# A change to a kernel

A Trainium2 kernel in raw Bass. Each change is traced through the code before it is run; then its result is given, and at the end why.

## The inputs

From the reference program:

~~~python
kernel_name = 'mk_seq_postln_d1_jaxref_r4_6c9aba'
~~~

The reference program's inputs, by name, type and shape:

~~~text
L0_attn_x: float32 [1, 4096, 256]
L0_attn_Wq: float32 [256, 256]
L0_attn_bq: float32 [256]
L0_attn_Wk: float32 [256, 64]
L0_attn_bk: float32 [64]
L0_attn_Wv: float32 [256, 64]
L0_attn_bv: float32 [64]
L0_attn_Wo: float32 [256, 256]
L0_attn_bo: float32 [256]
L0_ffn_W_r: float32 [256, 256]
L0_ffn_W_k: float32 [256, 256]
L0_ffn_W_v: float32 [256, 256]
L0_ffn_mu_r: float32 [256]
L0_ffn_mu_k: float32 [256]
~~~

## The kernel

This version passes the check below. Parts that the changes do not touch are left out, as marked.

~~~python
from contextlib import ExitStack
import concourse.bass as bass
from concourse import mybir
F32 = mybir.dt.float32
BF16 = mybir.dt.bfloat16
ALU = mybir.AluOpType
ACT = mybir.ActivationFunctionType
AX_X = mybir.AxisListType.X
P = 128
HEADS = 16
GROUPS = 4
HPG = HEADS // GROUPS
WINDOW = 128
BLK = 128
SUB = 32
NSUB = BLK // SUB
TILE_KEYS = WINDOW + SUB
SB_BLKS = 4
SB = SB_BLKS * BLK
NTILE = GROUPS * NSUB
TPB = 3
NMAXB = -(-NTILE // TPB)
NSCORE = 2 * GROUPS
PARTS = 3
MPARTS = 2
Q_RUNS = (3, 2, 1)
K_PART = (0, 0, 0, 1, 1, 2)
NREP = sum(Q_RUNS)
VCOL = 32
MASKED = -1e30
X_BO = 3
X_ROWS = 5
THREE_BANKS = (1, 2, 3)
EPS = 1e-5
def attention_channel_mix(nc, x_nat, x_feat, w_first, w_rest, out):
    S, D = out.shape[1], out.shape[2]
    DH = D // HEADS
    DKV = GROUPS * DH
    DC = D // P
    NBLK = S // BLK
    NSB = S // SB
    QCH = D // P
    NCH = QCH + 1
    ROWS = NREP * DH
    SCALE = float(DH) ** -0.5
    assert 2 * DKV == P and ROWS == 96 and NBLK % SB_BLKS == 0 and NSB % 2 == 0
    N_COLS = NCH + 2 * DC
    MU_COL = NCH
    assert QCH * 2 == HPG and GROUPS * SUB == BLK
    out_blk = out.rearrange("b (t p) d -> (b t) p d", p=BLK)
    q_dram = nc.dram_tensor("q_parts", [2, SB_BLKS, QCH, PARTS, P, BLK], BF16, kind="Internal").ap()
    k_dram = nc.dram_tensor("k_parts", [PARTS, DKV, S], BF16, kind="Internal").ap()
    HEAD = 2
    SPILLS = 16 * PARTS * QCH
    FEWER = SPILLS - 16 * QCH * (SB_BLKS - HEAD)
    K_STACKS = 16 * NREP
    Q_STACKS = 16 * len(Q_RUNS)
    WINDOW_OPS = 4
    MAX_IN = 16 * MPARTS
    with ExitStack() as ctx:
        def sb(name, shape, dt=F32):
            return ctx.enter_context(nc.sbuf_tensor(name, shape, dt))
        def bank(name, dt=F32):
            return ctx.enter_context(nc.psum_tensor(name, [P, 512], dt))
        def sem(name):
            return ctx.enter_context(nc.semaphore(name))
# ... lines 67 to 100 left out
        y1 = sb("y1", [P, D])
        stats1 = sb("stats1", [P, 6])
        mv1 = sb("mv1", [P, 2])
        var1 = sb("var1", [P, 1])
        rstd1 = sb("rstd1", [P, 1])
        shift1 = sb("shift1", [P, 1])
        x2 = sb("x2", [P, X_ROWS, D])
        x2_t = sb("x2_t", [P, DC, 1 + SB])
        diff = sb("diff", [P, DC, BLK])
# ... lines 110 to 114 left out
        y2 = [sb(f"y2_{i}", [P, D]) for i in range(2)]
        stats2 = sb("stats2", [P, 6])
        mv2 = [sb(f"mv2_{i}", [P, 2]) for i in range(2)]
        var2 = [sb(f"var2_{i}", [P, 1]) for i in range(2)]
        rstd2 = [sb(f"rstd2_{i}", [P, 1]) for i in range(2)]
        shift2 = [sb(f"shift2_{i}", [P, 1]) for i in range(2)]
        out_t = sb("out_t", [P, 2, D])
# ... lines 122 to 174 left out
        s_att_t = sem("s_att_t")
        s_atr = sem("s_atr")
        s_recip = sem("s_recip")
        s_att = sem("s_att")
        s_ctr = sem("s_ctr")
        s_att_c = sem("s_att_c")
        s_wo_ps = sem("s_wo_ps")
        s_y1 = sem("s_y1")
        s_ln1 = sem("s_ln1")
        s_rstd1 = sem("s_rstd1")
        s_shift1 = sem("s_shift1")
        s_x2 = sem("s_x2")
        s_x2tr = sem("s_x2tr")
        s_x2t = sem("s_x2t")
        s_x2p = sem("s_x2p")
        s_diff = sem("s_diff")
        s_mix = sem("s_mix")
        s_r = sem("s_r")
        s_k = sem("s_k")
        s_tanh = sem("s_tanh")
        s_relu = sem("s_relu")
        s_act_k = sem("s_act_k")
        s_v = sem("s_v")
        s_gated = sem("s_gated")
        s_y2 = sem("s_y2")
        s_ln2 = sem("s_ln2")
        s_rstd2 = sem("s_rstd2")
        s_shift2 = sem("s_shift2")
        s_out = sem("s_out")
        s_store = [sem("s_store0"), sem("s_store1")]
        def later(t, n):
            return not isinstance(t, int) or t >= n
        def at(j, par, d):
            return (j + d) % SB_BLKS, par ^ ((j + d) // SB_BLKS & 1)
        head = slice(0, HEAD * BLK)
        def cols(s):
            return slice(HEAD * BLK if s == 0 else 0, SB)
        def sliding(par, j, g, n):
            src = ks[0:ROWS, par, g:g + n, j * BLK:j * BLK + TILE_KEYS]
            (lanes, rows), (g_step, _), (k_step, _) = src.ap
            return bass.AP(src.tensor, src.offset,
                           [[lanes, rows], [g_step, n], [k_step * SUB, NSUB], [k_step, TILE_KEYS]])
        def head_bank(m):
            return (gen0, gen1, av_ps)[m]
        def loaded(s, par):
            return s * 8 + 16 - 8 * par
        def scored(t, i):
            if isinstance(t, int) and t == 0:
                return i // 2 + 1
            return t * NSCORE - NSCORE // 2 + i + 1
        def max_bank(t, j, i):
            if j in THREE_BANKS and later(t, 2):
                return (max_ps[0], max_ps[1], proj_ps)[i % 3]
            return max_ps[i % 2]
        LAST = NBLK - 1
        FIN = NBLK - 4
        def value_bank(u):
            return proj_ps if u == LAST else av_ps
        def r_bank(u):
            return max_ps[1] if u >= FIN else gen0
        def k_bank(u):
            return max_ps[0] if u >= FIN else gen0
        block = ctx.enter_context(nc.Block())
        def run(eng, start, step, finish):
            def superblock(s, par, left=2):
                for j in range(SB_BLKS if left else SB_BLKS - 2):
                    step(s, j, par, project=left > 0, coming=left > 1, maxima=left > 0 or j < SB_BLKS - 1,
                         scores=True)
            start()
            superblock(0, 0)
            for s in range(1, NSB - 3):
                superblock(s, s % 2)
            for left in (2, 1, 0):
                superblock(NSB - 1 - left, (NSB - 1 - left) % 2, left)
            finish()
        def behind(t, j, scores, n):
            return later(t, n) and (scores or j - n < SB_BLKS)
        @block.sync
        def _(sp):
            def load_x(s, par):
                if later(s, 2):
                    sp.wait_ge(s_proj, (s - 1) * NCH)
                    sp.nop(nofuse=True)
                sp.dma_start(x_t[:, par, :, cols(s)], x_feat[s][:, :, cols(s)]).then_inc(s_xt[par], 16)
            def load_rows(s, par):
                if later(s, 2):
                    sp.wait_ge(s_xbo, (s - 1) * SB_BLKS)
                    sp.nop(nofuse=True)
                sp.dma_start(x_in[:, par], x_nat[s]).then_inc(s_x[par], 16)
            def spill_q(s, par, m):
                sp.wait_ge(s_lo, s * NCH + m + 2)
                sp.nop(nofuse=True)
                if s == 0:
                    for j in range(HEAD, SB_BLKS):
                        sp.dma_start(q_dram[0, j, m].rearrange("a p t -> p a t"),
                                     parts[:, 1 + m, :, j * BLK:(j + 1) * BLK]).then_inc(s_spill_q, 16)
                else:
                    for a in range(PARTS):
                        sp.dma_start(q_dram[par, :, m, a].rearrange("j p t -> p j t"),
                                     parts[:, 1 + m, a, :].rearrange("p (j t) -> p j t", t=BLK)).then_inc(s_spill_q, 16)
            def spill_k(s):
                sp.wait_ge(s_lo, s * NCH + 1)
                sp.nop(nofuse=True)
                c = cols(s)
                sp.dma_start(k_dram[:, :, bass.ds(s * SB + c.start, SB - c.start)].rearrange("a p t -> p a t"),
                             parts[0:DKV, 0, :, c]).then_inc(s_spill_k, 16)
            def stack_k(s, par):
                sp.wait_ge(s_spill_k, s * 16 + 16)
                if later(s, 2):
                    sp.wait_ge(s_score, scored(s * SB_BLKS - SB_BLKS - 1, NSCORE - 1))
                sp.nop(nofuse=True)
                for r in range(NREP):
                    src = k_dram[K_PART[r]].rearrange("(g d) t -> d g t", d=DH)
                    if not later(s, 1):
                        sp.dma_start(ks[r * DH:(r + 1) * DH, par, :, WINDOW + HEAD * BLK:], src[:, :, HEAD * BLK:SB]).then_inc(s_stack_k, 16)
                    else:
                        sp.dma_start(ks[r * DH:(r + 1) * DH, par],
                                     src[:, :, bass.ds(s * SB - WINDOW, WINDOW + SB)]).then_inc(s_stack_k, 16)
            def stack_q(s, par, blocks, done):
                sp.wait_ge(s_spill_q, s * SPILLS + SPILLS - FEWER)
                if later(s, 2):
                    sp.wait_ge(s_score, scored(s * SB_BLKS - SB_BLKS - 1, NSCORE - 1))
                for i, n in enumerate(Q_RUNS):
                    row = sum(Q_RUNS[:i]) * DH
                    sp.dma_start(qs[row:row + n * DH, par, blocks].rearrange("r j (m x) g t -> r (j m) (x g t)", m=QCH),
                                 q_dram[par, blocks, :, 0:n].rearrange("j m a (d y) t -> (a d) (j m) (y t)", d=DH)
                                 ).then_inc(done, 16)
            def head_spill_k():
                sp.wait_ge(h_lo, 1)
                sp.nop(nofuse=True)
                sp.dma_start(k_dram[:, :, head].rearrange("a p t -> p a t"), parts[0:DKV, 0, :, head]).then_inc(h_spill_k, 16)
            def head_spill_q(m):
                sp.wait_ge(h_lo, m + 2)
                sp.nop(nofuse=True)
                for j in range(HEAD):
                    sp.dma_start(q_dram[0, j, m].rearrange("a p t -> p a t"),
                                 parts[:, 1 + m, :, j * BLK:(j + 1) * BLK]).then_inc(h_spill_q, 16)
            def head_stack_k():
                sp.wait_ge(h_spill_k, 16)
                sp.nop(nofuse=True)
                for r in range(NREP // 2):
                    sp.dma_start(ks[r * DH:(r + 1) * DH, 0, :, WINDOW:WINDOW + HEAD * BLK],
                                 k_dram[K_PART[r], :, head].rearrange("(g d) t -> d g t", d=DH)).then_inc(h_stack_k, 16)
            def max_in(t, j, par):
                sp.wait_ge(s_maxrow, t + 1)
                sp.nop(nofuse=True)
                for a in range(MPARTS):
                    sp.dma_start(qs[ROWS + a:ROWS + a + 1, par, j].rearrange("a h g t -> a (h g t)"),
                                 max_rows[a::MPARTS, j % 2]).then_inc(s_maxin, 16)
            def store(t, buf):
                sp.wait_ge(s_out, t + 1)
                sp.nop(nofuse=True)
                sp.dma_start(out_blk[t], out_t[:, buf]).then_inc(s_store[buf], 16)
            def load_head():
                sp.dma_start(x_t[:, 0, :, head], x_feat[0][:, :, head]).then_inc(h_x, 16)
            def start():
                load_head()
                load_x(0, 0)
                load_x(1, 1)
                sp.dma_start(rest_w[:, :], w_rest).then_inc(s_restw, 16)
                head_spill_k()
                head_spill_q(0)
                head_spill_q(1)
# ... lines 338 to 380 left out
            def finish():
                store(LAST - 6, 1)
                max_in(LAST, 3, 1)
                store(LAST - 5, 0)
                store(LAST - 4, 1)
                store(LAST - 3, 0)
                store(LAST - 2, 1)
                store(LAST - 1, 0)
                store(LAST, 1)
                for buf in range(2):
                    sp.wait_ge(s_store[buf], 16 * (NBLK // 2) + 1)
                    sp.nop(nofuse=True)
            run(sp, start, step, finish)
        @block.gpsimd
        def _(pool):
            def x_plus_bo(u):
                s, par, j = u // SB_BLKS, u // SB_BLKS % 2, u % SB_BLKS
                if u >= X_BO:
                    pool.wait_ge(s_y1, u - X_BO + 1)
                if u == 0:
                    pool.wait_ge(s_restw, 16)
                if j == 0:
                    pool.wait_ge(s_x[par], loaded(s, par))
                nc.gpsimd.tensor_tensor(x_bo[:, u % X_BO], x_in[:, par, j], bo_b, ALU.add).then_inc(s_xbo, 1)
            def low_part(s, m):
                pool.wait_ge(s_mid, s * NCH + m + 1)
                c = cols(s)
                nc.gpsimd.tensor_tensor(parts[:, m, 2, c], rest[:, m, c], parts[:, m, 1, c], ALU.subtract).then_inc(s_lo, 1)
            def head_low(m):
                pool.wait_ge(h_mid, m + 1)
                nc.gpsimd.tensor_tensor(parts[:, m, 2, head], rest[:, m, head], parts[:, m, 1, head], ALU.subtract).then_inc(h_lo, 1)
            def mask(t, i, buf):
                pool.wait_ge(s_exp, scored(t, i))
                pool.nop(nofuse=True)
                v = probs[:, buf, i].rearrange("p (h q) -> p h q", q=BLK)
                sign = 1 if i % 2 else -1
                nc.gpsimd.affine_select(out=v, in_=v, compare_op=ALU.is_ge if i % 2 else ALU.is_gt, fill=0.0,
                                        base=0, pattern=[[0, HPG], [sign, BLK]],
                                        channel_multiplier=-sign).then_inc(s_prob, 1)
            def rstd(u, var, mv, out_, shift, ready, done, shifted):
                pool.wait_ge(ready, u * 3 + 3)
                nc.gpsimd.tensor_tensor(out_[:, :], var[:, :], minus_half[:, :], ALU.pow).then_inc(done, 1)
                pool.wait_ge(done, u + 1)
                nc.gpsimd.tensor_scalar(shift[:, :], mv[:, 0:1], out_[:, 0:1], -1.0, ALU.mult,
                                        ALU.mult).then_inc(shifted, 1)
            def first_rstd(u):
                rstd(u, var1, mv1, rstd1, shift1, s_ln1, s_rstd1, s_shift1)
            def second_rstd(u):
                b = u % 2
                rstd(u, var2[b], mv2[b], rstd2[b], shift2[b], s_ln2, s_rstd2, s_shift2)
            def difference(u):
                pool.wait_ge(s_x2t, u + 1)
                if u:
                    pool.wait_ge(s_mix, u * 4)
                if u and u % SB_BLKS == 0:
                    pool.wait_ge(s_x2p, u // SB_BLKS)
                k0 = u % SB_BLKS * BLK
                nc.gpsimd.tensor_tensor(diff[:, :, :], x2_t[:, :, k0 + 1:k0 + 1 + BLK], x2_t[:, :, k0:k0 + BLK],
                                        ALU.subtract).then_inc(s_diff, 1)
            def constants():
                nc.gpsimd.memset(minus_half[:, :], -0.5).then_inc(s_const, 1)
                nc.gpsimd.memset(ident[:, :], 0.0).then_inc(s_const, 1)
                nc.gpsimd.memset(edge_f[:, :, :], 0.0).then_inc(s_const, 1)
                pool.wait_ge(s_const, 3)
                nc.gpsimd.affine_select(out=ident[:, :], in_=ident[:, :], compare_op=ALU.not_equal, fill=1.0, base=0,
                                        pattern=[[-1, P]], channel_multiplier=1).then_inc(s_ident, 1)
                pool.wait_ge(s_ident, 1)
                nc.gpsimd.affine_select(out=edge_f[ROWS:P, 0], in_=edge_f[ROWS:P, 0], compare_op=ALU.is_gt, fill=MASKED,
                                        base=0, pattern=[[1, SUB]], channel_multiplier=-1).then_inc(s_const, 1)
                nc.gpsimd.affine_select(out=edge_f[ROWS:P, 1], in_=edge_f[ROWS:P, 1], compare_op=ALU.is_ge, fill=MASKED,
                                        base=0, pattern=[[-1, SUB]], channel_multiplier=1).then_inc(s_const, 1)
                pool.wait_ge(s_const, 5)
                nc.gpsimd.memset(first_f[:, :, :], 0.0).then_inc(s_const, 1)
                pool.wait_ge(s_const, 6)
                nc.gpsimd.affine_select(out=first_f[:, :, :], in_=first_f[:, :, :], compare_op=ALU.is_ge, fill=MASKED,
                                        base=-WINDOW, pattern=[[SUB, NSUB], [1, TILE_KEYS]],
                                        channel_multiplier=0).then_inc(s_const, 1)
            def ones(par):
                if par:
                    pool.wait_ge(s_lo, NCH)
                else:
                    pool.wait_ge(h_lo, NCH)
                nc.gpsimd.memset(ks[ROWS:P, par], 1.0).then_inc(s_ones, 1)
                pool.wait_ge(s_ones, par + 1)
            def start():
                constants()
                head_low(0)
                head_low(1)
                head_low(2)
                ones(0)
                low_part(0, 0)
                low_part(0, 1)
                low_part(0, 2)
                ones(1)
                low_part(1, 0)
# ... lines 476 to 513 left out
            def finish():
                difference(LAST - 4)
                first_rstd(LAST - 3)
                mask(LAST - 1, 1, 0)
                mask(LAST - 1, 2, 0)
                x_plus_bo(LAST - 1)
                difference(LAST - 3)
                mask(LAST - 1, 0, 0)
                mask(LAST - 1, 5, 0)
# ... lines 523 to 528 left out
                mask(LAST, 1, LAST % 2)
                mask(LAST, 2, LAST % 2)
                second_rstd(LAST - 5)
                mask(LAST, 3, LAST % 2)
                mask(LAST, 4, LAST % 2)
                difference(LAST - 2)
                mask(LAST, 5, LAST % 2)
                mask(LAST, 6, LAST % 2)
                mask(LAST, 7, LAST % 2)
                second_rstd(LAST - 4)
                first_rstd(LAST - 1)
                x_plus_bo(LAST)
                difference(LAST - 1)
                second_rstd(LAST - 3)
                first_rstd(LAST)
                difference(LAST)
                second_rstd(LAST - 2)
                second_rstd(LAST - 1)
                second_rstd(LAST)
            run(pool, start, step, finish)
        @block.scalar
        def _(act):
            def high_part(s, m, ps=None):
                act.wait_ge(s_proj, s * NCH + m + 1)
                if later(s, 1):
                    if m:
                        act.wait_ge(s_spill_q, s * SPILLS - FEWER)
                        if s == 1:
                            act.wait_ge(h_spill_q, 16 * QCH * HEAD)
                    else:
                        act.wait_ge(s_spill_k, s * 16)
                        if s == 1:
# ... lines 561 to 569 left out
            def middle_part(s, m):
                act.wait_ge(s_rest, s * NCH + m + 1)
                c = cols(s)
                nc.scalar.copy(parts[:, m, 1, c], rest[:, m, c]).then_inc(s_mid, 1)
            def head_high(m):
                if m == 0:
                    act.wait_ge(s_first, 16)
                act.wait_ge(h_proj, m + 1)
                nc.scalar.activation(parts[:, m, 0, head], head_bank(m)[:, head], ACT.Identity,
                                     bias=small_cols[:, m:m + 1]).then_inc(h_hi, 1)
                if m == 0:
                    nc.scalar.activation(kv_proj[:, head], head_bank(m)[:, head], ACT.Identity,
                                         bias=small_cols[:, 0:1]).then_inc(h_pcp, 1)
            def head_middle(m):
                act.wait_ge(h_rest, m + 1)
                nc.scalar.copy(parts[:, m, 1, head], rest[:, m, head]).then_inc(h_mid, 1)
            def exps(t, i, buf):
                act.wait_ge(s_score, scored(t, i))
                if i <= 1 and later(t, 2):
                    act.wait_ge(s_av, t - 1)
                nc.scalar.activation(probs[:, buf, i], score_ps[i % 2][:, :], ACT.Exp, scale=SCALE).then_inc(s_exp, 1)
            def window_copy(t, s, j, par, half):
                if half == 0:
                    if t == 0:
                        act.wait_ge(s_zero, 1)
                        act.wait_ge(h_stack_k, K_STACKS)
                    elif t == HEAD or j == 0:
                        act.wait_ge(s_stack_k, s * K_STACKS + K_STACKS)
                    if later(t, 2):
                        act.wait_ge(s_maxsc, (t - 1) * NMAXB)
                g, n = GROUPS // WINDOW_OPS * half, GROUPS // WINDOW_OPS
                nc.scalar.copy(windows[0:ROWS, j % 2, g:g + n], sliding(par, j, g, n)).then_inc(s_window, 1)
            def att_t_copy(u):
                act.wait_ge(s_av, u + 1)
                nc.scalar.copy(att_t[:, :], value_bank(u)[:, :]).then_inc(s_att_t, 1)
            def att_c_copy(u):
                act.wait_ge(s_ctr, u + 1)
                nc.scalar.copy(att_c[:, :, :],
                               value_bank(u)[:, 0:D].rearrange("p (c q) -> p c q", q=BLK)).then_inc(s_att_c, 1)
            def first_norm(u):
                act.wait_ge(s_shift1, u + 1)
                if u >= X_ROWS:
                    act.wait_ge(s_x2tr, u - X_ROWS + 1)
                    act.wait_ge(s_y2, u - X_ROWS + 1)
                nc.scalar.activation(x2[:, u % X_ROWS], y1[:, :], ACT.Identity, bias=shift1[:, 0:1],
                                     scale=rstd1[:, 0:1]).then_inc(s_x2, 1)
            def x2_t_copy(u):
                act.wait_ge(s_x2tr, u + 1)
                if u >= SB_BLKS:
                    act.wait_ge(s_mix, (u - 2) * 4)
                k0 = 1 + u % SB_BLKS * BLK
                nc.scalar.copy(x2_t[:, :, k0:k0 + BLK],
                               gen1[:, 0:DC * BLK].rearrange("p (c q) -> p c q", q=BLK)).then_inc(s_x2t, 1)
            def tanh(u):
                act.wait_ge(s_r, u + 1)
                if u >= FIN:
                    act.wait_ge(s_gated, u - 1)
                nc.scalar.activation(tanh_r[u % 2][:, :], r_bank(u)[:, 0:D], ACT.Tanh, scale=0.5).then_inc(s_tanh, 1)
            def relu(u):
                if u > LAST - 5:
                    act.wait_ge(s_act_k, u)
                act.wait_ge(s_k, u + 1)
                nc.scalar.activation(relu_k[:, :, :], k_bank(u)[:, 0:DC * BLK].rearrange("p (c q) -> p c q", q=BLK),
                                     ACT.Relu).then_inc(s_relu, 1)
            def square(u):
                if u > LAST - 5:
                    act.wait_ge(s_v, u)
                act.wait_ge(s_relu, u + 1)
                nc.scalar.activation(act_k[:, :, :], relu_k[:, :, :], ACT.Square).then_inc(s_act_k, 1)
            def second_norm(u):
                act.wait_ge(s_shift2, u + 1)
                if u >= 2:
                    act.wait_ge(s_store[u % 2], 16 * (u // 2) + 1)
                nc.scalar.activation(out_t[:, u % 2], y2[u % 2][:, :], ACT.Identity, bias=shift2[u % 2][:, 0:1],
                                     scale=rstd2[u % 2][:, 0:1]).then_inc(s_out, 1)
            def head_stack_k():
                act.wait_ge(h_spill_k, 16)
                for r in range(NREP // 2, NREP):
                    act.dma_start(ks[r * DH:(r + 1) * DH, 0, :, WINDOW:WINDOW + HEAD * BLK],
                                  k_dram[K_PART[r], :, head].rearrange("(g d) t -> d g t", d=DH)).then_inc(h_stack_k, 16)
            def head_stack_q():
                act.wait_ge(h_spill_q, 16 * QCH * HEAD)
                for i, n in enumerate(Q_RUNS):
                    row = sum(Q_RUNS[:i]) * DH
                    act.dma_start(qs[row:row + n * DH, 0, 0:HEAD].rearrange("r j (m x) g t -> r (j m) (x g t)", m=QCH),
                                  q_dram[0, 0:HEAD, :, 0:n].rearrange("j m a (d y) t -> (a d) (j m) (y t)", d=DH)
                                  ).then_inc(h_stack_q, 16)
            def first_rows():
                act.dma_start(x_in[:, 0], x_nat[0]).then_inc(s_x[0], 16)
            def loads():
                act.dma_start(first[:, :], w_first).then_inc(s_first, 16)
                act.wait_ge(s_const, 1)
                nc.scalar.activation(warm[:, :], minus_half[:, :], ACT.Exp)
# ... lines 663 to 749 left out
            def finish():
                second_norm(LAST - 6)
                exps(LAST - 1, 0, 0)
                exps(LAST - 1, 1, 0)
                first_norm(LAST - 3)
                att_t_copy(LAST - 2)
                exps(LAST - 1, 2, 0)
# ... lines 757 to 769 left out
                relu(LAST - 3)
                first_norm(LAST - 2)
                square(LAST - 3)
                att_t_copy(LAST - 1)
                exps(LAST, 3, LAST % 2)
                exps(LAST, 4, LAST % 2)
                x2_t_copy(LAST - 2)
                second_norm(LAST - 5)
                exps(LAST, 5, LAST % 2)
                att_c_copy(LAST - 1)
                exps(LAST, 6, LAST % 2)
                tanh(LAST - 3)
                exps(LAST, 7, LAST % 2)
                att_t_copy(LAST)
                first_norm(LAST - 1)
                x2_t_copy(LAST - 1)
                relu(LAST - 2)
                att_c_copy(LAST)
                square(LAST - 2)
                relu(LAST - 1)
                second_norm(LAST - 4)
                tanh(LAST - 2)
                first_norm(LAST)
                square(LAST - 1)
                x2_t_copy(LAST)
                second_norm(LAST - 3)
                tanh(LAST - 1)
                second_norm(LAST - 2)
                relu(LAST)
                square(LAST)
                tanh(LAST)
                second_norm(LAST - 1)
                second_norm(LAST)
            run(act, start, step, finish)
        @block.vector
        def _(dve):
            def rest_part(s, m, ps=None):
                dve.wait_ge(s_hi, s * NCH + m + 1)
                if m == 0:
                    dve.wait_ge(s_pcp, s + 1)
                if later(s, 1):
                    dve.wait_ge(s_lo, s * NCH - NCH + m + 1)
                c = cols(s)
                nc.vector.scalar_tensor_tensor(out=rest[:, m, c], in0=(ps or proj_ps)[:, c],
                                               scalar=small_cols[:, m:m + 1], in1=parts[:, m, 0, c],
                                               op0=ALU.add, op1=ALU.subtract).then_inc(s_rest, 1)
            def head_rest(m):
                dve.wait_ge(h_hi, m + 1)
                if m == 0:
                    dve.wait_ge(h_pcp, 1)
                nc.vector.scalar_tensor_tensor(out=rest[:, m, head], in0=head_bank(m)[:, head],
                                               scalar=small_cols[:, m:m + 1], in1=parts[:, m, 0, head],
                                               op0=ALU.add, op1=ALU.subtract).then_inc(h_rest, 1)
            def val_copy(s, par):
                dve.wait_ge(s_vtr, s + 1)
                if later(s, 2):
                    dve.wait_ge(s_av, s * SB_BLKS - 3)
                nc.vector.tensor_copy(vals[:, par, :, :, 0:DH],
                                      proj_ps[:, 0:SB].rearrange("p (j x g d) -> p j x g d", x=2, g=GROUPS, d=DH)[:, :, 1]
                                      ).then_inc(s_val, 1)
            def tile_q(t, s, j, par):
                if t == 0:
                    dve.wait_ge(h_stack_q, Q_STACKS)
                elif j == 0:
                    dve.wait_ge(s_stack0, s * Q_STACKS)
                elif j == (HEAD if s == 0 else 1):
                    dve.wait_ge(s_stack, s * Q_STACKS + Q_STACKS)
                nc.vector.tensor_copy(q_tiles[0:ROWS, j % 2].rearrange("r n (h q) -> r n h q", q=SUB),
                                      qs[0:ROWS, par, j].rearrange("r h g (n q) -> r (g n) h q", q=SUB)
                                      ).then_inc(s_tiles, 1)
            def tile_max(t, j, i):
                n = min(TPB, NTILE - TPB * i)
                dve.wait_ge(s_maxsc, t * NMAXB + i + 1)
                nc.vector.tensor_reduce(neg_max[:, TPB * i:TPB * i + n],
                                        max_bank(t, j, i)[:, 0:n * TILE_KEYS].rearrange("p (n k) -> p n k", k=TILE_KEYS),
                                        AX_X, ALU.max, negate=True).then_inc(s_max, 1)
            def turn_max(t, j):
                dve.wait_ge(s_max, t * NMAXB + NMAXB)
                nc.vector.tensor_copy(max_parts[:, :, 0], neg_max[:, :]).then_inc(s_mx, 1)
                dve.wait_ge(s_mx, t * 2 + 1)
                nc.vector.tensor_tensor(max_parts[:, :, 1], neg_max[:, :], max_parts[:, :, 0], ALU.subtract).then_inc(s_mx, 1)
                dve.wait_ge(s_mx, t * 2 + 2)
                if later(t, 2):
                    dve.wait_ge(s_maxin, t * MAX_IN - MAX_IN)
                nc.vector.transpose(max_rows[:, j % 2], max_parts[:, :, :].rearrange("p n a -> p (n a)")).then_inc(s_maxrow, 1)
            def moments(u, y, y_done, stats, mv, var, done):
                dve.wait_ge(y_done, u + 1)
                nc.vector.bn_stats(stats[:, :], y[:, :]).then_inc(done, 1)
                dve.wait_ge(done, u * 3 + 1)
                dve.nop(nofuse=True)
                nc.vector.bn_aggr(mv[:, :], stats[:, :]).then_inc(done, 1)
                dve.wait_ge(done, u * 3 + 2)
                nc.vector.tensor_scalar(var[:, :], mv[:, 1:2], EPS, None, ALU.add).then_inc(done, 1)
            def token_before(u):
                if u and u % SB_BLKS == 0:
                    dve.wait_ge(s_x2t, u)
                    nc.vector.tensor_copy(x2_t[:, :, 0:1], x2_t[:, :, SB:SB + 1]).then_inc(s_x2p, 1)
            def mixed(u, w):
                dve.wait_ge(s_diff, u + 1)
                if u:
                    dve.wait_ge(s_k if w else s_r, u)
                k0 = u % SB_BLKS * BLK
                for c in range(DC):
                    nc.vector.scalar_tensor_tensor(
                        out=mix[:, w, c], in0=diff[:, c],
                        scalar=small_cols[:, MU_COL + w * DC + c:MU_COL + w * DC + c + 1],
                        in1=x2_t[:, c, k0:k0 + BLK], op0=ALU.mult, op1=ALU.add).then_inc(s_mix, 1)
            def gate(u):
                dve.wait_ge(s_v, u + 1)
                dve.wait_ge(s_tanh, u + 1)
                nc.vector.scalar_tensor_tensor(out=gated[:, :], in0=tanh_r[u % 2][:, :], scalar=1.0,
                                               in1=gen0[:, 0:D], op0=ALU.add, op1=ALU.mult).then_inc(s_gated, 1)
            def second_residual(u):
                dve.wait_ge(s_gated, u + 1)
                dve.wait_ge(s_x2, u + 1)
                if u >= 2:
                    dve.wait_ge(s_out, u - 1)
                nc.vector.scalar_tensor_tensor(out=y2[u % 2][:, :], in0=gated[:, :], scalar=0.5,
                                               in1=x2[:, u % X_ROWS], op0=ALU.mult, op1=ALU.add).then_inc(s_y2, 1)
                moments(u, y2[u % 2], s_y2, stats2, mv2[u % 2], var2[u % 2], s_ln2)
            def normalise(u):
                dve.wait_ge(s_atr, u + 1)
                acc = value_bank(u)[:, :].rearrange("p (h g v) -> p h g v", h=HPG, v=VCOL)
                rc = recip[:, :].rearrange("p (h g v) -> p h g v", h=HPG, v=1)
                nc.vector.reciprocal(rc, acc[:, :, :, DH:DH + 1]).then_inc(s_recip, 1)
                dve.wait_ge(s_recip, u + 1)
                if u:
                    dve.wait_ge(s_ctr, u)
                nc.vector.tensor_tensor(att[:, :].rearrange("p (g h v) -> p h g v", g=GROUPS, v=DH),
                                        acc[:, :, :, 0:DH], rc.to_broadcast([P, HPG, GROUPS, DH]),
                                        ALU.mult).then_inc(s_att, 1)
            def first_residual(u):
                dve.wait_ge(s_wo_ps, u + 1)
                dve.wait_ge(s_xbo, u + 1)
                if u:
                    dve.wait_ge(s_x2, u)
                nc.vector.tensor_tensor(y1[:, :], gen1[:, 0:D], x_bo[:, u % X_BO],
                                        ALU.add).then_inc(s_y1, 1)
                moments(u, y1, s_y1, stats1, mv1, var1, s_ln1)
            def constants():
                nc.vector.memset(idle_rows[:, :], 0.0).then_inc(s_idle, 1)
                nc.vector.memset(windows[ROWS:P].rearrange("r b g n k -> r (b g n) k")[:, :, SUB:WINDOW], 0.0).then_inc(s_masks, 1)
                nc.vector.memset(ks[0:ROWS, 0, :, 0:WINDOW], 0.0).then_inc(s_zero, 1)
                dve.wait_ge(s_ident, 1)
                nc.vector.tensor_copy(ident_b[:, :], ident[:, :]).then_inc(s_masks, 1)
                dve.wait_ge(s_const, 5)
                dve.wait_ge(s_masks, 2)
                for buf in range(2):
                    nc.vector.tensor_copy(q_tiles[ROWS:P, buf].rearrange("r n (h q) -> r (n h) q", q=SUB),
                                          ident_b[ROWS:P, ROWS:P].unsqueeze(1).to_broadcast([SUB, NTILE * HPG, SUB])
                                          ).then_inc(s_masks, 1)
                    for e, k0 in enumerate((0, WINDOW)):
                        nc.vector.tensor_copy(windows[ROWS:P, buf, :, :, k0:k0 + SUB].rearrange("r g n k -> r (g n) k"),
                                              edge_f[ROWS:P, e].unsqueeze(1).to_broadcast([SUB, NTILE, SUB])
                                              ).then_inc(s_masks, 1)
            def fills():
                nc.vector.memset(vals[:, :, :, :, DH:DH + 1], 1.0).then_inc(s_zero, 1)
                nc.vector.memset(vals[:, :, :, :, DH + 1:], 0.0).then_inc(s_zero, 1)
                nc.vector.memset(x2_t[:, :, 0:1], 0.0).then_inc(s_zero, 1)
                for buf in range(2):
                    nc.vector.memset(out_t[:, buf, 0:1], 0.0).then_inc(s_store[buf], 1)
            def mask_copy():
                dve.wait_ge(s_const, 7)
                nc.vector.tensor_copy(first_mask[:, :, :], first_f[:, :, :]).then_inc(s_masks, 1)
            def window_half(t):
                dve.wait_ge(h_stack_k, K_STACKS)
                g = GROUPS // 2
                nc.vector.tensor_copy(windows[0:ROWS, t, g:], sliding(0, t, g, GROUPS - g)).then_inc(s_window_v, 1)
# ... lines 938 to 960 left out
            def step(s, j, par, project, coming, maxima, scores):
# ... lines 962 to 991 left out
                if maxima and (project or j < SB_BLKS - 2):
                    tile_q(t + 2, s if j < SB_BLKS - 2 else s + 1, *at(j, par, 2))
                if f4:
                    second_residual(t - 4)
# ... lines 996 to 1003 left out
            def finish():
# ... lines 1005 to 1016 left out
                turn_max(LAST, 3)
                normalise(LAST - 2)
                mixed(LAST - 3, 1)
                mixed(LAST - 3, 0)
                first_residual(LAST - 2)
                second_residual(LAST - 5)
                gate(LAST - 4)
                second_residual(LAST - 4)
                normalise(LAST - 1)
                mixed(LAST - 2, 1)
                gate(LAST - 3)
                first_residual(LAST - 1)
                second_residual(LAST - 3)
                mixed(LAST - 2, 0)
                normalise(LAST)
                mixed(LAST - 1, 1)
                first_residual(LAST)
                mixed(LAST - 1, 0)
                gate(LAST - 2)
                second_residual(LAST - 2)
                mixed(LAST, 1)
                mixed(LAST, 0)
                gate(LAST - 1)
                second_residual(LAST - 1)
                gate(LAST)
                second_residual(LAST)
            run(dve, start, step, finish)
        @block.tensor
        def _(pe):
            def head_chunk(m):
                if m == 0:
                    pe.wait_ge(s_first, 16)
                    pe.wait_ge(h_x, 16)
                for c in range(DC):
                    ins = nc.tensor.matmul(head_bank(m)[:, head], wqkv[:, c, m * P:(m + 1) * P], x_t[:, 0, c, head],
                                           start=(c == 0), stop=(c == DC - 1))
                ins.then_inc(h_proj, 1)
            def project_chunk(s, m, par, ps=None):
                if m == 0:
# ... lines 1056 to 1073 left out
            def v_turn(s):
# ... lines 1075 to 1078 left out
                if s == 1:
                    pe.wait_ge(s_val, 1)
                else:
                    pe.wait_ge(s_rest, s * NCH + (NCH if later(s, 1) else 1))
                if later(s, 2):
                    pe.wait_ge(s_max, ((s - 1) * SB_BLKS + 3) * NMAXB)
# ... lines 1085 to 1088 left out
            def max_scores(t, j, par, i, s=0, project=False):
# ... lines 1090 to 1104 left out
                elif j in THREE_BANKS and later(t, 2):
                    if i == 2:
# ... lines 1107 to 1110 left out
                        else:
                            pe.wait_ge(s_val, s + 2 if project else s + 1)
                    elif i > 2:
                        pe.wait_ge(s_max, t * NMAXB + i - 2)
# ... lines 1115 to 1127 left out
            def score(t, j, par, i):
# ... lines 1129 to 1135 left out
                elif i > 1:
                    pe.wait_ge(s_exp, scored(t, i) - 1)
                k0 = j * BLK + (WINDOW if i % 2 else 0)
                nc.tensor.matmul(score_ps[i % 2][:, :].rearrange("p (h q) -> p h q", q=BLK),
                                 ks[0:ROWS + MPARTS, par, g, k0:k0 + BLK], qs[0:ROWS + MPARTS, par, j, :, g, :],
                                 start=True, stop=True).then_inc(s_score, 1)
            def values(t, j, par, half):
# ... lines 1143 to 1158 left out
            def keep_running(out_ps, n):
                pe.wait_ge(s_idle, 1)
                for _ in range(n):
                    nc.tensor.matmul(out_ps[:, :], idle_rows[:, 0:P], idle_rows[:, :], start=True, stop=True)
            def second_product(u):
                pe.wait_ge(s_act_k, u + 1)
                if u >= FIN:
                    pe.wait_ge(s_gated, u)
                for c in range(DC):
                    ins = nc.tensor.matmul(gen0[:, 0:D], act_k[:, c], w_t[:, 2, c], start=(c == 0),
                                           stop=(c == DC - 1))
                ins.then_inc(s_v, 1)
            def turn_x2(u):
                pe.wait_ge(s_x2, u + 1)
                for c in range(DC):
                    ins = nc.tensor.transpose(gen1[:, c * BLK:(c + 1) * BLK], x2[:, u % X_ROWS, c * P:(c + 1) * P],
                                              ident[:, :])
                ins.then_inc(s_x2tr, 1)
            def turn_back(u):
                pe.wait_ge(s_att_t, u + 1)
                for h in range(HPG):
                    ins = nc.tensor.transpose(value_bank(u)[:, h * P:(h + 1) * P], att_t[:, h * BLK:(h + 1) * BLK],
                                              ident[:, :])
                ins.then_inc(s_atr, 1)
            def turn_attention(u):
                pe.wait_ge(s_att, u + 1)
                for c in range(DC):
                    ins = nc.tensor.transpose(value_bank(u)[:, c * BLK:(c + 1) * BLK], att[:, c * P:(c + 1) * P],
                                              ident[:, :])
                ins.then_inc(s_ctr, 1)
            def r_product(u):
                if u >= FIN:
                    pe.wait_ge(s_mix, u * 4 + 4)
                    pe.wait_ge(s_max, NBLK * NMAXB)
                    pe.wait_ge(s_tanh, u)
                else:
                    pe.wait_ge(s_mix, u * 4 + 2)
                    if u:
# ... lines 1197 to 1201 left out
            def k_product(u):
                if u >= FIN:
                    pe.wait_ge(s_mix, u * 4 + 2)
                    pe.wait_ge(s_max, NBLK * NMAXB)
                    pe.wait_ge(s_relu, u)
                else:
                    pe.wait_ge(s_mix, u * 4 + 4)
                    pe.wait_ge(s_tanh, u + 1)
# ... lines 1210 to 1214 left out
            def output_product(u):
                if u == 0:
                    pe.wait_ge(s_restw, 16)
                pe.wait_ge(s_att_c, u + 1)
                if u:
                    pe.wait_ge(s_x2t, u)
                for c in range(DC):
                    ins = nc.tensor.matmul(gen1[:, 0:D], att_c[:, c], wo[:, c], start=(c == 0),
                                           stop=(c == DC - 1))
                ins.then_inc(s_wo_ps, 1)
# ... lines 1225 to 1364 left out
def _columns(a, n):
    return a.reshape(n, P).T
def kernel(**inputs):
# ... lines 1368 to 1370 left out
    def given(name):
        return np.asarray(inputs[name])
    x = given("L0_attn_x")
    B, S, D = x.shape
    DH = D // HEADS
    NSB, DC = B * S // SB, D // P
    x_nat = x.reshape(NSB, SB_BLKS, P, D).transpose(0, 2, 1, 3)
    x_feat = x.reshape(NSB, SB, DC, P).transpose(0, 3, 2, 1)
    def by_lane(a):
        return a.reshape(a.shape[:-1] + (GROUPS, 2, 2, DH)).swapaxes(-4, -3).swapaxes(-3, -1).reshape(a.shape)
# ... lines 1381 to 1391 left out
    for name, a in (("x_nat", x_nat), ("x_feat", x_feat), ("w_first", w_first), ("w_rest", w_rest)):
        arrays[name] = np.ascontiguousarray(a)
        args.append(nc.dram_tensor(name, a.shape, mybir.dt.from_np(a.dtype), kind="ExternalInput").ap())
    args.append(nc.dram_tensor("out_0", x.shape, F32, kind="ExternalOutput").ap())
# ... lines 1396 to 1399 left out
~~~

## The check

Each version is built for the chip and then run in the instruction-level simulator with its race detector on. The run must end, and the outputs must be finite and agree with the reference within bounds. A version can fail by a data race, a semaphore race, a deadlock, NaN or inf, wrong values, a read of memory that it has not written, or a refusal by the build. The simulator fills memory that was never written with NaN and refuses most reads of bytes that still belong to an earlier tile. The race detector takes semaphore waits and drains, with what follows from them, as order. Queue order serves between TensorE's matmuls and transposes, except in the row-tile case below; on another engine it does not order a compute instruction's write after an earlier compute instruction's read, whatever the distance. It also counts as data races, when nothing orders them, two engines on one PSUM bank and 32-partition quadrant, reads included; two matmuls from different row tiles of one tiling mode into one bank and quadrant; and two Pool instructions in which different Q7 cores both read or both write the same 16 partitions, the cores being counted from each operand's start partition. A wait on an engine's compute instruction covers its earlier compute instructions. Most reads of SBUF or PSUM bytes last written under another tensor's name are refused, padding included.

## Change 1, to the kernel above

~~~diff
--- before.py
+++ after.py
@@ -227,6 +227,7 @@
                 return (max_ps[0], max_ps[1], proj_ps)[i % 3]
             return max_ps[i % 2]
         LAST = NBLK - 1
+        BY_VECTOR = LAST - 1
         FIN = NBLK - 4
         def value_bank(u):
             return proj_ps if u == LAST else av_ps
@@ -420,6 +421,8 @@
             def rstd(u, var, mv, out_, shift, ready, done, shifted):
                 pool.wait_ge(ready, u * 3 + 3)
                 nc.gpsimd.tensor_tensor(out_[:, :], var[:, :], minus_half[:, :], ALU.pow).then_inc(done, 1)
+                if u >= BY_VECTOR:
+                    return
                 pool.wait_ge(done, u + 1)
                 nc.gpsimd.tensor_scalar(shift[:, :], mv[:, 0:1], out_[:, 0:1], -1.0, ALU.mult,
                                         ALU.mult).then_inc(shifted, 1)
@@ -538,10 +541,8 @@
                 second_rstd(LAST - 4)
                 first_rstd(LAST - 1)
                 x_plus_bo(LAST)
-                difference(LAST - 1)
                 second_rstd(LAST - 3)
                 first_rstd(LAST)
-                difference(LAST)
                 second_rstd(LAST - 2)
                 second_rstd(LAST - 1)
                 second_rstd(LAST)
@@ -781,7 +782,6 @@
                 tanh(LAST - 3)
                 exps(LAST, 7, LAST % 2)
                 att_t_copy(LAST)
-                first_norm(LAST - 1)
                 x2_t_copy(LAST - 1)
                 relu(LAST - 2)
                 att_c_copy(LAST)
@@ -789,7 +789,6 @@
                 relu(LAST - 1)
                 second_norm(LAST - 4)
                 tanh(LAST - 2)
-                first_norm(LAST)
                 square(LAST - 1)
                 x2_t_copy(LAST)
                 second_norm(LAST - 3)
@@ -798,8 +797,6 @@
                 relu(LAST)
                 square(LAST)
                 tanh(LAST)
-                second_norm(LAST - 1)
-                second_norm(LAST)
             run(act, start, step, finish)
         @block.vector
         def _(dve):
@@ -906,6 +903,20 @@
                 nc.vector.tensor_tensor(y1[:, :], gen1[:, 0:D], x_bo[:, u % X_BO],
                                         ALU.add).then_inc(s_y1, 1)
                 moments(u, y1, s_y1, stats1, mv1, var1, s_ln1)
+            def difference(u):
+                dve.wait_ge(s_x2t, u + 1)
+                k0 = u % SB_BLKS * BLK
+                nc.vector.tensor_tensor(diff[:, :, :], x2_t[:, :, k0 + 1:k0 + 1 + BLK], x2_t[:, :, k0:k0 + BLK],
+                                        ALU.subtract).then_inc(s_diff, 1)
+            def first_norm(u):
+                dve.wait_ge(s_rstd1, u + 1)
+                nc.vector.tensor_scalar(x2[:, u % X_ROWS], y1[:, :], mv1[:, 0:1], rstd1[:, 0:1],
+                                        ALU.subtract, ALU.mult).then_inc(s_x2, 1)
+            def second_norm(u):
+                dve.wait_ge(s_rstd2, u + 1)
+                dve.wait_ge(s_store[u % 2], 16 * (u // 2) + 1)
+                nc.vector.tensor_scalar(out_t[:, u % 2], y2[u % 2][:, :], mv2[u % 2][:, 0:1], rstd2[u % 2][:, 0:1],
+                                        ALU.subtract, ALU.mult).then_inc(s_out, 1)
             def constants():
                 nc.vector.memset(idle_rows[:, :], 0.0).then_inc(s_idle, 1)
                 nc.vector.memset(windows[ROWS:P].rearrange("r b g n k -> r (b g n) k")[:, :, SUB:WINDOW], 0.0).then_inc(s_masks, 1)
@@ -1026,20 +1037,26 @@
                 mixed(LAST - 2, 1)
                 gate(LAST - 3)
                 first_residual(LAST - 1)
+                first_norm(LAST - 1)
                 second_residual(LAST - 3)
                 mixed(LAST - 2, 0)
                 normalise(LAST)
+                difference(LAST - 1)
                 mixed(LAST - 1, 1)
                 first_residual(LAST)
+                first_norm(LAST)
                 mixed(LAST - 1, 0)
                 gate(LAST - 2)
                 second_residual(LAST - 2)
+                difference(LAST)
                 mixed(LAST, 1)
                 mixed(LAST, 0)
                 gate(LAST - 1)
                 second_residual(LAST - 1)
+                second_norm(LAST - 1)
                 gate(LAST)
                 second_residual(LAST)
+                second_norm(LAST)
             run(dve, start, step, finish)
         @block.tensor
         def _(pe):
~~~

### Trace

1. The diff, hunk by hunk.
 - `BY_VECTOR = LAST - 1`: a new Python constant.
 - `rstd` on Pool: for `u >= BY_VECTOR` it returns after the pow, so s_shift1 and s_shift2 get no increment for the last two blocks.
 - Pool `finish`: drops `difference(LAST - 1)` and `difference(LAST)` (diff, s_diff).
 - ACT `finish`: drops `first_norm` of the last two blocks (x2, s_x2) and `second_norm` of the last two (out_t, s_out).
 - Vector: new `difference`, `first_norm` and `second_norm`, writing diff, x2 and out_t; they read x2_t, y1, y2, mv and rstd and increment s_diff, s_x2 and s_out.
 - Vector `finish`: six calls placed. No PSUM bank is involved.

2. Legality. `tensor_scalar` takes mv1[:, 0:1] and rstd1[:, 0:1], both [P,1] fp32, as pointer scalars of one dtype, which the Trainium skill requires of two pointer scalars. All operands are in SBUF and start at partition 0, so no start quadrants differ. (y - mean) * rstd equals y*rstd + (-mean*rstd). Space does not grow.

3. Does anything still wait for the missing shifts? The printed waits on s_shift1 and s_shift2 are in ACT's `first_norm` and `second_norm`, and their last remaining calls are for LAST-2, which wants LAST-1 increments. Pool gives increments for blocks 0..LAST-2, which is LAST-1. Closed.

4. `difference` on Vector lost `wait_ge(s_mix, u * 4)`. Is the write to diff ordered after the earlier `mixed` reads, given that queue order does not serve?
 - For LAST-1, the preceding readers are mixed(LAST-2, 1) and mixed(LAST-2, 0). Between them and the write, `normalise(LAST)` issues its reciprocal and runs `dve.wait_ge(s_recip, u + 1)`. The wait on that later instruction covers the mixes.
 - For LAST, mixed(LAST-1, 0) is followed by gate(LAST-2), then `dve.wait_ge(s_gated, u + 1)` in second_residual(LAST-2). Closed.
 - The dropped s_x2p wait applies only to u % 4 == 0. LAST is 3 mod 4, so the two blocks have residues 2 and 3.

5. Can s_diff mix increments of two engines? Pool makes LAST-1 of them. mixed(LAST-2, 1) on Vector waits s_diff >= LAST-1 before Vector adds its first. The mixes then wait LAST and LAST+1, each met only by the intended increment. Closed.

6. first_norm(LAST-1).
 - s_x2: ACT makes LAST-1 increments. first_residual(LAST-1) runs `dve.wait_ge(s_x2, u)` with u = LAST-1 just before, so all ACT increments are in.
 - y1 and mv1: written by Vector. Pool's pow waits s_ln1 >= 3u+3, and Vector then waits s_rstd1 >= u+1, so the chain covers y1, mv1 and rstd1.
 - x2 slot (LAST-1)%5 last held LAST-6. Its Vector read is covered by the s_y2 waits inside `moments` of LAST-5. Its PE read, turn_x2(LAST-6), is covered through s_x2tr, x2_t_copy, s_x2t, Pool's `difference` and the s_diff wait of mixed(LAST-2, 1).
 - first_norm(LAST) takes the slot of LAST-5: second_residual(LAST-5) waits its own s_y2, and the same PE chain holds.
 - first_residual(LAST) rewrites y1 after waiting s_x2 >= LAST, which is first_norm(LAST-1). The later mv1 write follows that wait too.

7. Could the moved order deadlock? first_norm(LAST-1) needs Pool's first_rstd(LAST-1), behind second_rstd(LAST-4); second_residual(LAST-4) is earlier on Vector. first_norm(LAST) needs second_rstd(LAST-3) ahead of it on Pool, and second_residual(LAST-3) precedes first_residual(LAST). difference(LAST-1) waits x2_t_copy(LAST-1), whose x2 came from the earlier Vector first_norm. difference(LAST) waits x2_t_copy(LAST), which follows square(LAST-1) and mixed(LAST-1, 1). PE's `finish` is left out, so its interleaving cannot be checked; the printed lines show no cycle.

8. s_out is the third semaphore handed over. ACT's final increment is second_norm(LAST-2), raising it to LAST-1. Vector's second_norm(LAST-1) should raise it to LAST. Is the first ordered before the second? Vector's nearest waits on other engines ahead of it are:
 - second_residual(LAST-1): `dve.wait_ge(s_out, u - 1)` is LAST-2, covering only blocks 0..LAST-3.
 - `dve.wait_ge(s_store[u % 2], 16 * (u // 2) + 1)`: LAST-1 is even, so buffer 0. The count is the memset's 1 plus 16 for each even block up to LAST-3. It covers store(LAST-3), not LAST-2.
 - `dve.wait_ge(s_rstd2, u + 1)`: Pool's pow for LAST-1. Pool there waits only s_ln2 and its own semaphores, nothing from ACT's second_norm(LAST-2).
 - gate(LAST-1): s_tanh >= LAST means tanh(LAST-1), and ACT's list reads `tanh(LAST - 1)`, then `second_norm(LAST - 2)`, then `relu(LAST)`. The tanh comes before, so its completion says nothing. s_v >= LAST needs square(LAST-1), earlier still.
 - mixed(LAST, ·): s_diff, and s_r or s_k >= LAST. Those products are for LAST-1; their printed waits reach s_tanh or s_relu >= LAST-1, also earlier. difference(LAST) reaches x2_t_copy(LAST), before second_norm(LAST-3).

9. Could a left-out PE order supply the edge? Only a wait on ACT work after second_norm(LAST-2) would: relu(LAST), square(LAST) or tanh(LAST). second_product(LAST) waits for square(LAST), but also `pe.wait_ge(s_gated, u)`, so gate(LAST-1) must come first; it cannot precede the s_v that gate(LAST-1) needs. The printed r_product(LAST) wait reaches only tanh(LAST-1), and k_product(LAST) only relu(LAST-1). No edge arises there.

10. Who is hurt? Sync's store(LAST-2, 1) waits `s_out >= LAST-1`. With ACT at LAST-2 increments, either ACT's second_norm(LAST-2) or Vector's second_norm(LAST-1) meets it. If Vector's does, the store reads out_t[:, 1] before ACT has written it. One wait can be met by different increments of two unordered engines.

11. The remaining places. second_residual(LAST) waits s_out >= LAST-1 for y2[1], but gate(LAST) has already waited tanh(LAST), which follows second_norm(LAST-2) on ACT, so y2 and rstd2[1] are safe. second_norm(LAST) waits for store(LAST-2) in buffer 1. y2 and mv2 for the two Vector norms are covered by `moments` waits and the s_rstd2 chain.

12. Weighing. The handovers of s_diff and s_x2 are closed by waits; that of s_out is not. ACT may well finish first in time, but the detector goes by order, and none exists. The unordered store read is a consequence of the ambiguous wait, so the forecast is a semaphore race on s_out at store(LAST-2), with a data race on out_t as the lesser possibility.

Verdict before the run: it fails with a semaphore race (chance of passing: 7 in 100).

### Result

The version failed with a semaphore race.

~~~text
SemaphoreRace: DVE (I-5354) increments semaphore 177:s_out from 30 to 31 and is not ordered after SP (I-569)'s wait for it >= 30, which can be met by Activation (I-3338) (incremented it to 30) and also by this update: on hardware the wait may pass after either.
~~~

## Trying a fix

Steps 8 and 10 found this fault: I-5354 is Vector's second_norm(LAST - 1), 30 to 31; I-3338 is ACT's second_norm(LAST - 2), reaching 30; I-569 is SP's store(LAST - 2, 1), waiting for 30. Vector must wait for s_out >= u before incrementing.

~~~diff
--- before.py
+++ after.py
@@ -915,4 +915,5 @@
             def second_norm(u):
                 dve.wait_ge(s_rstd2, u + 1)
+                dve.wait_ge(s_out, u)
                 dve.wait_ge(s_store[u % 2], 16 * (u // 2) + 1)
                 nc.vector.tensor_scalar(out_t[:, u % 2], y2[u % 2][:, :], mv2[u % 2][:, 0:1], rstd2[u % 2][:, 0:1],
~~~

At LAST - 1 the new wait needs 30, so Vector's increment follows every increment that SP's wait counts. At LAST it needs Vector's own 31. ACT's second_norm(LAST - 2) needs Pool's second_rstd(LAST - 2), fed by an earlier second_residual, and an older store, so no cycle appears. Counts and space stay unchanged. The s_x2 and s_diff handovers already have such waits; a fault hidden behind this one remains the main risk. Chance of passing: 90 in 100.

The patched version passed the check.

The run confirms that the added `dve.wait_ge(s_out, u)` leaves no race or deadlock in the simulator; the patched version was not run on a chip. It cures the fault and keeps the whole change, but gives up the freedom of Vector's block 30 normalisation to overlap ACT's for block 29. At u = 31 the line adds no needed order, since `moments` has already waited behind Vector's own block 30 increment. The printed lines show no other place to mend.

## Why change 1 failed

The rule, one wait that two unordered increments can meet, comes from the message. An increment that the wait does not count is safe when it is ordered after the wait, or after the increments that the wait counted. Before the change ACT alone raised `s_out`, so its own order kept the counts apart.

A chip could be harmed. The Trainium skill says engines synchronise only by semaphores, and ACT's second_norm(LAST - 2) may finish after Vector's increment. Block 29 would then be stored from an `out_t` buffer not yet rewritten. No run shown here produced that wrong output.

The trace in hindsight. Step 8 decided it and step 10 named the pair; the counts of both hold. The PE orders in steps 7 and 9 rested partly on left-out lines. The message settles that none of them orders Vector's increment after SP's wait, and the patched version's run that the shared Vector order does not deadlock, even with one more wait on ACT. The stale read of `out_t` that step 12 ranked second is gone in the patched version, whose Vector increment cannot come until ACT has made its last one.

To carry over. When the last iterations of a producer move to another engine but keep its semaphore, check, for each wait that the old engine's increments are meant to meet, that the new engine's first increment is ordered after that wait or after the increments that it counts. Check each semaphore handed over separately, since here `s_diff` and `s_x2` had such a wait and `s_out` did not.
